# A change to a kernel

A Trainium2 kernel in raw Bass. Each change is traced through the code before it is run; then its result is given, and at the end why.

## The inputs

From the reference program:

~~~python
kernel_name = 'mk_macaron_d1_jaxref_r8_d968ab'
_drawn_inputs = setup_inputs
def setup_inputs(seed: int=0):
    np.random.seed(seed)
    _w = jnp.asarray
    def _L0_attn_setup():
        import jax, jax.numpy as jnp
        import numpy as np
        D_MODEL = 128
        N_HEADS = 4
        N_KV_HEADS = 2
        HEAD_DIM = D_MODEL // N_HEADS
        N_REP = N_HEADS // N_KV_HEADS
        EPS_RMS = 1e-06
        EPS_NORM = 1e-12
        def _rmsnorm(x, w):
            var = jnp.mean(jnp.square(x), axis=-1, keepdims=True)
            return x * jax.lax.rsqrt(var + EPS_RMS) * w
        def _l2norm(x):
            n = jnp.sqrt(jnp.sum(jnp.square(x), axis=-1, keepdims=True))
            return x / jnp.maximum(n, EPS_NORM)
        key = jax.random.key(seed)
        ks = jax.random.split(key, 8)
        B, L = (2, 512)
        s = 0.02
        return {'x': jax.random.normal(ks[0], (B, L, D_MODEL), dtype=jnp.float32), 'norm_w': jnp.ones((D_MODEL,), dtype=jnp.float32), 'Wq': jax.random.normal(ks[1], (D_MODEL, N_HEADS * HEAD_DIM), dtype=jnp.float32) * s, 'Wk': jax.random.normal(ks[2], (D_MODEL, N_KV_HEADS * HEAD_DIM), dtype=jnp.float32) * s, 'Wv': jax.random.normal(ks[3], (D_MODEL, N_KV_HEADS * HEAD_DIM), dtype=jnp.float32) * s, 'Wo': jax.random.normal(ks[4], (N_HEADS * HEAD_DIM, D_MODEL), dtype=jnp.float32) * s, 'gate': jnp.asarray(0.1, dtype=jnp.float32), 'log_temperature': jnp.asarray(np.log(10.0), dtype=jnp.float32)}
    _L0_attn_in = _L0_attn_setup()
    def _L0_ffn_setup():
        import jax, jax.numpy as jnp
        import numpy as np
        DIM = 128
        HIDDEN = 384
        SCALE = 1.0 / 127.0
        def _dequant(w_int, dtype):
            return w_int.astype(dtype) * jnp.asarray(SCALE, dtype)
        key = jax.random.key(seed)
        k_x, k_g, k_u, k_d = jax.random.split(key, 4)
        x = jax.random.normal(k_x, (4, 256, DIM), dtype=jnp.float32)
        w_gate = jax.random.randint(k_g, (HIDDEN, DIM), -127, 128, dtype=jnp.int32)
        w_up = jax.random.randint(k_u, (HIDDEN, DIM), -127, 128, dtype=jnp.int32)
        w_down = jax.random.randint(k_d, (DIM, HIDDEN), -127, 128, dtype=jnp.int32)
        return {'x': x, 'w_gate': w_gate, 'w_up': w_up, 'w_down': w_down}
    _L0_ffn_in = _L0_ffn_setup()
    _d = {'L0_attn_x': _L0_attn_in['x'], 'L0_attn_norm_w': _L0_attn_in['norm_w'], 'L0_attn_Wq': _L0_attn_in['Wq'], 'L0_attn_Wk': _L0_attn_in['Wk'], 'L0_attn_Wv': _L0_attn_in['Wv'], 'L0_attn_Wo': _L0_attn_in['Wo'], 'L0_attn_gate': _L0_attn_in['gate'], 'L0_attn_log_temperature': _L0_attn_in['log_temperature'], 'L0_ffn_w_gate': _L0_ffn_in['w_gate'], 'L0_ffn_w_up': _L0_ffn_in['w_up'], 'L0_ffn_w_down': _L0_ffn_in['w_down']}
    _x0 = _d['L0_attn_x']
    _d['L0_attn_x'] = jax.random.normal(jax.random.fold_in(jax.random.key(seed), 1), (8, 1024, 128), dtype=_x0.dtype)
    del _x0
    return _d
def setup_inputs(seed=0):
    import zlib
    import numpy as np
    out = dict(_drawn_inputs(seed))
    spreads = {'L0_attn_norm_w': (1.0, 0.6)}
    factors = {'L0_attn_Wq': 64.0, 'L0_attn_Wk': 64.0, 'L0_attn_Wv': 64.0, 'L0_attn_Wo': 64.0}
    for name, (base, spread) in spreads.items():
        noise = np.random.default_rng([zlib.crc32(name.encode()), seed]).standard_normal(out[name].shape)
        drawn = base * np.exp(spread * noise) if base else spread * noise
        out[name] = jnp.asarray(drawn.astype(out[name].dtype))
    for name, factor in factors.items():
        out[name] = (out[name] * factor).astype(out[name].dtype)
    return out
~~~

## The kernel

This version passes the check below. Parts that the changes do not touch are left out, as marked.

~~~python
import concourse.bass as bass
from concourse import mybir
from contextlib import ExitStack
dt = mybir.dt
ALU = mybir.AluOpType
ACT = mybir.ActivationFunctionType
AXX = mybir.AxisListType.X
def macaron_kernel(nc, x, norm_w, wq, wk, wv, wo, gate, log_temp, w_gate, w_up, w_down, out):
    f32, f16, bf16, i32 = dt.float32, dt.float16, dt.bfloat16, dt.int32
    P = 128
    B, L, D = x.shape
    HID = w_gate.shape[0]
    NJ = HID // P
    DQ, DK = wq.shape[1], wk.shape[1]
    HD = 32
    NH, NKV = DQ // HD, DK // HD
    NQK = NH + NKV
    TPC = 4
    CH = TPC * P
    NT = B * L // P
    NC = NT // TPC
    TPB = L // P
    QCS = L // CH
    LN_EPS, RMS_EPS, L2_MIN = 1e-5, 1e-6, 1e-12
    QSCALE = 64.0
    MASKED = -3e38
# ... lines 27 to 29 left out
    with ctx:
        def sb(name, shape, d=f32):
            return ctx.enter_context(nc.sbuf_tensor(name, shape, d))
        def sem(name):
            return ctx.enter_context(nc.semaphore(name))
        X = sb("X", [P, NT, D])
# ... lines 36 to 41 left out
        one = sb("one", [P, TPC])
# ... lines 43 to 46 left out
        WT = sb("WT", [P, 2, 3 * NJ, P], f16)
        qkvo = sb("qkvo", [P, DQ + 2 * DK + D])
        QKVO = sb("QKVO", [P, 2, DQ + 2 * DK + D], f16)
        NQKV = DQ + 2 * DK
# ... lines 51 to 67 left out
        MV = [sb(f"MV{i}", [P, TPC, 2]) for i in range(2)]
        RS = [sb(f"RS{i}", [P, TPC]) for i in range(2)]
        XN = [sb(f"XN{i}", [P, TPC, P]) for i in range(2)]
        XS = [sb(f"XS{i}", [P, 2, TPC, P], f16) for i in range(2)]
        XT = [sb(f"XT{i}", [P, 2, CH], f16) for i in range(2)]
        SG = [sb(f"SG{i}", [P, CH]) for i in range(NJ)]
        H = [sb(f"H{i}", [P, CH]) for i in range(NJ)]
        HH = [sb(f"HH{i}", [P, NJ, CH], f16) for i in range(2)]
        HL = [sb(f"HL{i}", [P, NJ, CH], f16) for i in range(2)]
        rv = sb("rv", [P, TPC])
        RMS = sb("RMS", [P, TPC])
        A1 = sb("A1", [P, TPC])
        B1 = sb("B1", [P, TPC])
        SQ = sb("SQ", [P, TPC, NQK * HD])
        SS = [sb(f"SS{i}", [P, TPC, NQK]) for i in range(2)]
        R = [sb(f"R{i}", [P, TPC, NQK]) for i in range(2)]
        QN = sb("QN", [P, TPC, NQK, HD])
        ST = sb("ST", [P, TPC, NQK, 4, HD], f16)
        QT = [sb(f"QT{i}", [P, NH, L], f16) for i in range(2)]
        KT = [sb(f"KT{i}", [P, NKV, L], f16) for i in range(2)]
        V = [sb(f"V{i}", [P, TPB, NQKV]) for i in range(2)]
        PT = [sb(f"PT{i}", [P, NH, CH]) for i in range(2)]
        PVS = sb("PVS", [P, 2, CH])
        RD = sb("RD", [P, CH])
        bridge = sb("bridge", [P, 1])
        ON = sb("ON", [P, CH])
        OH = sb("OH", [P, CH], f16)
        OL = sb("OL", [P, CH], f16)
        bank = [ctx.enter_context(nc.psum_tensor(f"bank{i}", [P, 2, CH], f32)) for i in range(4)]
        GU = bank[0:2]
        XP = bank[2][:, 0, :].bitcast(f16).rearrange("p (s n) -> p s n", s=2)
        DN = [bank[3][:, i, :].rearrange("p (t d) -> p t d", t=TPC) for i in range(2)]
        SP_ = bank[0:2]
        PVD = bank[2][:, :, :]
        MB = [bank[3][:, i, :] for i in range(2)]
        s_xl = [sem(f"s_xl{i}") for i in range(2)]
        s_xin = [sem(f"s_xin{i}") for i in range(2)]
        (s_w, s_wo_in, s_one, s_wready, s_wprep, s_wt, s_wpe, s_kact, s_const) = [sem("s_" + n) for n in (
            "w", "wo_in", "one", "wready", "wprep", "wt", "wpe", "kact", "const")]
        (s_stat, s_rstd, s_xn, s_xh, s_xp, s_xt, s_gu, s_silu, s_h, s_hh, s_hl, s_dn,
         s_res, s_out) = [sem("s_" + n) for n in (
            "stat", "rstd", "xn", "xh", "xp", "xt", "gu", "silu", "h", "hh", "hl", "dn",
            "res", "out")]
        (a_stat, a_rstd, a_coef, a_xn, a_y, a_xh, a_xl, a_sq, a_ss, a_r, a_qn, a_hi, a_h2, a_lo, a_full,
         a_free, a_cp, a_s, a_exp, a_pv, a_pvc, a_rd, a_on, a_oh, a_ol) = [sem("a_" + n) for n in (
            "stat", "rstd", "coef", "xn", "y", "xh", "xl", "sq", "ss", "r", "qn", "hi", "h2", "lo",
            "full", "free", "cp", "s", "exp", "pv", "pvc", "rd", "on", "oh", "ol")]
        block = ctx.enter_context(nc.Block())
        def drive(eng, step, n, head, tail):
            for i in range(head):
                step(i, i)
            with eng.Fori(0, (n - head - tail) // 2) as it:
                for u in range(2):
                    step(head + u, it * 2 + (head + u))
            for i in range(n - tail, n):
                step(i, i)
        def tiles(c):
            return X[:, bass.ds(c * TPC, TPC), :] if not isinstance(c, int) else \
                X[:, c * TPC:(c + 1) * TPC, :]
        def tile(c, t):
            if isinstance(c, int):
                return X[:, c * TPC + t, :]
            return X[:, bass.ds(c * TPC + t, 1), :].rearrange("p t d -> p (t d)")
        def ffn_x_lo(e, k, c, ph):
            e.wait_ge(s_xh, c + NC * ph + 1)
            e.tensor_tensor(XS[k % 2][:, 1, :, :], XN[k % 2][:, :, :], XS[k % 2][:, 0, :, :],
                            ALU.subtract).then_inc(s_xl[k % 2], 2)
        def ffn_dve(e, ph):
            def stats(k, c):
                if ph == 0:
                    e.wait_ge(s_xin[k % 2], (c - k % 2) * 8 + 16)
                g = c + NC * ph
                if k >= 1 or ph:
                    e.wait_ge(s_stat, 2 * g)
                for t in range(TPC):
                    i = e.bn_stats(bns[:, t, :], tile(c, t))
                i.then_inc(s_stat, 1)
            def aggregate(k, c):
                for t in range(TPC):
                    i = e.bn_aggr(MV[k % 2][:, t, :], bns[:, t, :])
                i.then_inc(s_stat, 1)
            def normalise(k, c):
                g = c + NC * ph
                e.wait_ge(s_rstd, 2 * g + 2)
                if k >= 2 or ph:
                    e.wait_ge(s_xl[k % 2], g - k % 2)
                for t in range(TPC):
                    i = e.tensor_scalar(XN[k % 2][:, t, :], tile(c, t), MV[k % 2][:, t, 0:1],
                                        RS[k % 2][:, t:t + 1], ALU.subtract, ALU.mult)
                i.then_inc(s_xn, 1)
            def hidden(k, c, j):
                n = (c + NC * ph) * NJ + j
                q = (k * NJ + j) % 2
                e.wait_ge(s_silu, n + 1)
                if k >= 1 or ph:
                    e.wait_ge(s_hh, n - NJ + 1)
                    e.wait_ge(s_hl, n - NJ + 1)
                e.scalar_tensor_tensor(H[j][:, :], SG[j][:, :], k_isilu[:, 0:1], GU[q][:, 1, :],
                                       ALU.mult, ALU.mult).then_inc(s_h, 1)
            def residual(k, c):
                e.wait_ge(s_dn, c + NC * ph + 1)
                e.scalar_tensor_tensor(tiles(c), DN[k % 2], k_ffn[:, 0:1], tiles(c),
                                       ALU.mult, ALU.add).then_inc(s_res, 1)
            def step(k, c):
                if k + 3 < NC:
                    e.wait_ge(s_stat, 2 * (c + 3 + NC * ph) + 1)
                if k + 2 < NC:
                    normalise(k + 2, c + 2)
                if k + 3 < NC:
                    aggregate(k + 3, c + 3)
                hidden(k, c, 0)
                hidden(k, c, 1)
                if k + 2 < NC and k % 2:
                    ffn_x_lo(e, k + 2, c + 2, ph)
                if k >= 2:
                    residual(k - 2, c - 2)
                hidden(k, c, 2)
                if k + 4 < NC:
                    stats(k + 4, c + 4)
# ... lines 187 to 198 left out
        def ffn_pool(e, ph):
            def rstd(k, c):
                g = c + NC * ph
                e.wait_ge(s_stat, 2 * g + 2)
                if k >= 2 or ph:
                    e.wait_ge(s_xn, g - 1)
                e.tensor_tensor(RS[k % 2][:, :], MV[k % 2][:, :, 1], eps_ln[:, :], ALU.add)\
                    .then_inc(s_rstd, 1)
                e.wait_ge(s_rstd, 2 * g + 1)
                e.tensor_tensor(RS[k % 2][:, :], RS[k % 2][:, :], nhalf[:, 0:TPC], ALU.pow)\
                    .then_inc(s_rstd, 1)
            def h_lo(k, c, j):
                n = (c + NC * ph) * NJ + j
                e.wait_ge(s_hh, n + 1)
                e.tensor_tensor(HL[k % 2][:, j, :], H[j][:, :], HH[k % 2][:, j, :],
                                ALU.subtract).then_inc(s_hl, 1)
            def step(k, c):
                if k >= 1:
                    h_lo(k - 1, c - 1, 1)
                    h_lo(k - 1, c - 1, 2)
                if k + 2 < NC and not k % 2:
                    ffn_x_lo(e, k + 2, c + 2, ph)
                if k + 3 < NC:
                    rstd(k + 3, c + 3)
                h_lo(k, c, 0)
# ... lines 224 to 230 left out
        def ffn_act(e, ph):
            def x_hi(k, c):
                g = c + NC * ph
                e.wait_ge(s_xn, g + 1)
                if k >= 2 or ph:
                    e.wait_ge(s_xp, g - 1)
                e.activation(XS[k % 2][:, 0, :, :], XN[k % 2][:, :, :], ACT.Copy).then_inc(s_xh, 1)
            def xt_out(k, c):
                e.wait_ge(s_xp, c + NC * ph + 1)
                e.activation(XT[k % 2][:, :, :], XP, ACT.Copy).then_inc(s_xt, 1)
            def silu(k, c, j):
                n = (c + NC * ph) * NJ + j
                q = (k * NJ + j) % 2
                e.wait_ge(s_gu, n + 1)
                if k >= 1 or ph:
                    e.wait_ge(s_h, n - NJ + 1)
                e.activation(SG[j][:, :], GU[q][:, 0, :], ACT.Silu, scale=k_silu[:, 0:1])\
                    .then_inc(s_silu, 1)
            def h_hi(k, c, j):
                n = (c + NC * ph) * NJ + j
                e.wait_ge(s_h, n + 1)
                if j == 0 and (k >= 2 or ph):
                    e.wait_ge(s_dn, c + NC * ph - 1)
                e.activation(HH[k % 2][:, j, :], H[j][:, :], ACT.Copy)\
                    .then_inc(s_hh, 1)
            def step(k, c):
                if k >= 1:
                    h_hi(k - 1, c - 1, 2)
                silu(k, c, 0)
                if k + 2 < NC:
                    x_hi(k + 2, c + 2)
                silu(k, c, 1)
                h_hi(k, c, 0)
                silu(k, c, 2)
                if k + 1 < NC:
                    xt_out(k + 1, c + 1)
                h_hi(k, c, 1)
# ... lines 268 to 272 left out
        def ffn_pe(e, ph, low):
            def x_t(k, c):
                g = c + NC * ph
                e.wait_ge(s_xl[k % 2], g - k % 2 + 2)
                if k >= 1 or ph:
                    e.wait_ge(s_xt, g)
                for part in range(2):
                    for t in range(TPC):
                        i = e.transpose(XP[:, part, t * P:(t + 1) * P], XS[k % 2][:, part, t, :],
                                        ident16[:, :])
                i.then_inc(s_xp, 1)
# ... lines 284 to 296 left out
            def down(k, c):
# ... lines 298 to 309 left out
                i.then_inc(s_dn, 1)
            def step(k, c):
                for j in range(NJ):
                    gate_up(k, c, j)
                    if j == 1 and k + 1 < NC:
                        x_t(k + 1, c + 1)
                if k >= 1:
                    down(k - 1, c - 1)
            x_t(0, 0)
            drive(e, step, NC, 4, 4)
            down(NC - 1, NC - 1)
        groups = [(qc, i) for qc in range(QCS) for i in range(TPC * (qc + 1))]
        NG = len(groups)
        G0 = TPC
        USES = {2: [("x", 0)], 3: [("qkv", 0, 0), ("qkv", 0, 1), ("x", 1)],
                4: [("qkv", 1, 0), ("qkv", 1, 1)], 5: [("wo", 1)],
                7: [("t", 0, 0), ("t", 0, 1)], 8: [("t", 0, 2), ("wo", 0)],
                10: [("t", 1, 0), ("t", 1, 1)], 11: [("t", 1, 2)]}
        FIRST = [("x", 0), ("qkv", 0, 0), ("qkv", 0, 1), ("x", 1), ("qkv", 1, 0), ("qkv", 1, 1)] + \
                [("t", h, j) for h in range(2) for j in range(3)]
        def uses_in(k, g):
            return [u for u in USES.get(g, [])
                    if not (u[0] != "wo" and k == B - 1) and not (u == ("wo", 1) and k == 0)]
        seq = [(None, u) for u in FIRST] + [(k, u) for k in range(B) for g in range(NG)
                                            for u in uses_in(k, g)] + [(B, ("wo", 1))]
        reads = {a_cp: 0, a_free: 0}
        USE = {}
        for n, (k, u) in enumerate(seq):
            s = a_cp if u[0] == "qkv" else a_free
            reads[s] += 1
            USE[k, u] = (n, s, reads[s])
        PER = {a_cp: 4, a_free: 10, a_full: 14}
        def at_batch(s, k, b, v):
            return v if k is None or isinstance(b, int) else v + (b - k) * PER[s]
        def await_full(e, k, b, u):
            n = USE[k, u][0]
            e.wait_ge(a_full, at_batch(a_full, k, b, n + 1))
            return MB[n % 2]
        def await_read(e, k, b, u):
            n, s, v = USE[k, u]
            e.wait_ge(s, at_batch(s, k, b, v))
        def width(g):
            qc, i = groups[g]
            return CH - max(0, i - TPC * qc) * P
        def att_pe(e):
            def scores(k, b, g, hp):
# ... lines 356 to 358 left out
                G = b * NG + g
                if k * NG + g >= 1:
                    e.wait_ge(a_exp, 2 * G + hp - 1)
                if hp == 0 and i == 0:
                    u = ("t", qc, 2)
                    await_read(e, *((k - 1, b - 1) if k else (None, None)), u)
                diag = i >= TPC * qc
                for h in range(2):
# ... lines 367 to 374 left out
            def weigh(k, b, g):
                qc, i = groups[g]
                n = width(g)
                G = b * NG + g
                e.wait_ge(a_exp, 2 * G + 2)
                if i == 0 and k * QCS + qc >= 1:
                    e.wait_ge(a_pvc, b * QCS + qc)
                done = i >= TPC * qc
                for h in range(NH):
                    v0 = DQ + DK + HD * (h // 2)
                    e.matmul(PVD[HD * h:HD * h + HD, 0, CH - n:CH], V[k % 2][:, i, v0:v0 + HD],
                             PT[g % 2][:, h, 0:n], start=i == 0, stop=done, skip_group_check=True)
                for h in range(NH):
                    i_ = e.matmul(PVD[HD * h:HD * h + HD, 1, CH - n:CH], ones32[:, :],
                                  PT[g % 2][:, h, 0:n], start=i == 0, stop=done,
                                  skip_group_check=True)
                i_.then_inc(a_pv, 1)
            def use(k, b, u):
                rb = 0 if k is None else b + 1 if u[0] != "wo" else b - u[1]
                n = USE[k, u][0]
                q = n % 2
                if n >= 2:
                    pk, pu = seq[n - 2]
                    if k is None or isinstance(b, int):
                        await_read(e, pk, pk, pu)
                    else:
                        await_read(e, pk, b + (pk - k), pu)
                m16 = MB[q].bitcast(f16)
                if u[0] == "x":
                    half = u[1]
                    e.wait_ge(a_xl, rb * 2 + half + 1)
                    for part in range(2):
                        for t in range(TPC):
                            i_ = e.transpose(m16[:, (part * TPC + t) * P:(part * TPC + t + 1) * P],
                                             XS[half][:, part, t, :], ident16[:, :])
                elif u[0] == "qkv":
                    half = u[1]
                    await_read(e, k, b, ("x", half))
                    for t in range(2):
                        tt = 2 * u[2] + t
                        for a, (xp, wp) in enumerate([(0, 0), (1, 0), (0, 1)]):
                            i_ = e.matmul(MB[q][:, t * NQKV:(t + 1) * NQKV],
                                          XT[half][:, xp, tt * P:(tt + 1) * P],
                                          QKVO[:, wp, 0:NQKV], start=a == 0, stop=a == 2)
                elif u[0] == "t":
                    e.wait_ge(a_lo, rb * 2 + u[1] + 1)
                    e.wait_ge(a_h2, rb * 2 + u[1] + 1)
                    for h in range(2):
                        for t in range(TPC):
                            i_ = e.transpose(
                                m16[:, (h * TPC + t) * P:(h * TPC + t + 1) * P],
                                ST[:, t, 2 * u[2] + h, :, :].rearrange("p s d -> p (s d)"),
                                ident16[:, :])
                else:
                    e.wait_ge(a_ol, rb * 2 + u[1] + 1)
                    for t in range(TPC):
                        for a, (o_, wp) in enumerate([(OH, 0), (OL, 0), (OH, 1)]):
                            i_ = e.matmul(MB[q][:, t * P:(t + 1) * P], o_[:, t * P:(t + 1) * P],
                                          QKVO[:, wp, NQKV:], start=a == 0, stop=a == 2)
                i_.then_inc(a_full, 1)
            for u in FIRST:
                use(None, None, u)
            scores(0, 0, 0, 0)
            scores(0, 0, 0, 1)
            def step(k, b):
                for g in range(NG):
                    if g + 1 < NG:
                        scores(k, b, g + 1, 0)
                        scores(k, b, g + 1, 1)
                    elif k + 1 < B:
                        scores(k + 1, b + 1, 0, 0)
                        scores(k + 1, b + 1, 0, 1)
                    weigh(k, b, g)
                    for u in uses_in(k, g):
                        use(k, b, u)
            drive(e, step, B, 1, 1)
            use(B, B, ("wo", 1))
        def att_act(e):
            def exps(k, b, g):
                n = width(g)
                G = b * NG + g
                for hp in range(2):
                    e.wait_ge(a_s, 2 * G + hp + 1)
                    if hp == 0 and k * NG + g >= 2:
                        e.wait_ge(a_pv, G - 1)
                    e.activation(PT[g % 2][:, 2 * hp:2 * hp + 2, 0:n], SP_[hp][:, :, 0:n], ACT.Exp,
                                 scale=k_exp[:, 0:1]).then_inc(a_exp, 1)
            def x_hi(m, half):
                e.wait_ge(a_xn, m + 1)
                e.activation(XS[half][:, 0, :, :], XN[half][:, :, :], ACT.Copy).then_inc(a_xh, 1)
            def qkv_out(kk, m, k, b, half):
                for c in range(2):
                    src = await_full(e, k, b, ("qkv", half, c))
                    t0 = half * TPC + 2 * c
                    e.activation(V[kk % 2][:, t0:t0 + 2, :], src.rearrange("p (t n) -> p t n", t=2),
                                 ACT.Copy).then_inc(a_cp, 1)
                await_read(e, k, b, ("qkv", half, 1))
                t0 = half * TPC
                if not (isinstance(m, int) and m < 1):
                    e.wait_ge(a_ss, 2 * m - 1)
                e.activation(SQ[:, :, :], V[kk % 2][:, t0:t0 + TPC, 0:DQ + DK], ACT.Square)\
                    .then_inc(a_sq, 1)
            def stack_hi(m):
                e.wait_ge(a_qn, m + 1)
                e.activation(ST[:, :, :, 0, :], QN[:, :, :, :], ACT.Copy).then_inc(a_hi, 1)
            def o_hi(m):
                e.wait_ge(a_on, m + 1)
                e.activation(OH[:, :], ON[:, :], ACT.Copy).then_inc(a_oh, 1)
            def pv_out(m, G, first=False):
                e.wait_ge(a_pv, G)
                if not first:
                    e.wait_ge(a_on, m)
                e.activation(PVS[:, :, :], PVD, ACT.Copy).then_inc(a_pvc, 1)
            for half in range(2):
                x_hi(half, half)
            for half in range(2):
                qkv_out(0, half, None, None, half)
            for half in range(2):
                stack_hi(half)
            exps(0, 0, 0)
            def step(k, b):
                m0 = 2 * (b + 1)
                for g in range(NG):
                    if g == 0 and k >= 1:
                        pv_out(b * 2 - 1, b * NG)
                    if g == G0:
                        pv_out(b * 2, b * NG + G0, k == 0)
                    if g + 1 < NG:
                        exps(k, b, g + 1)
                    elif k + 1 < B:
                        exps(k + 1, b + 1, 0)
                    if g == 4 and k >= 1:
                        o_hi(b * 2 - 1)
                    if g == 7:
                        o_hi(b * 2)
                    if k + 1 < B:
                        if g in (1, 2):
                            x_hi(m0 + g - 1, g - 1)
                        if g in (3, 5):
                            qkv_out(k + 1, m0 + (g == 5), k, b, int(g == 5))
                        if g in (6, 8):
                            stack_hi(m0 + (g == 8))
            drive(e, step, B, 1, 1)
            pv_out(B * 2 - 1, B * NG)
            o_hi(B * 2 - 1)
        def att_pool(e):
            def rstds(m, first):
                e.wait_ge(a_stat, 2 * m + 2)
                if not first:
                    e.wait_ge(a_xn, m)
                    e.wait_ge(a_y, m)
                e.tensor_tensor(rv[:, :], MV[0][:, :, 1], eps_ln[:, :], ALU.add).then_inc(a_coef, 1)
                e.wait_ge(a_coef, 5 * m + 1)
                e.tensor_tensor(RMS[:, :], rv[:, :], eps_rms[:, :], ALU.mult).then_inc(a_coef, 1)
                e.wait_ge(a_coef, 5 * m + 2)
                e.tensor_tensor(RMS[:, :], RMS[:, :], MV[0][:, :, 1], ALU.add)
                e.tensor_tensor(rv[:, :], rv[:, :], nhalf[:, 0:TPC], ALU.pow).then_inc(a_coef, 1)
                e.wait_ge(a_coef, 5 * m + 3)
                e.tensor_tensor(RMS[:, :], RMS[:, :], nhalf[:, 0:TPC], ALU.pow).then_inc(a_rstd, 1)
                e.tensor_tensor(A1[:, :], rv[:, :], one[:, :], ALU.add).then_inc(a_coef, 1)
                e.tensor_tensor(B1[:, :], rv[:, :], MV[0][:, :, 0], ALU.mult).then_inc(a_coef, 1)
            def x_lo(m, half):
                e.wait_ge(a_xh, m + 1)
                e.tensor_tensor(XS[half][:, 1, :, :], XN[half][:, :, :], XS[half][:, 0, :, :],
                                ALU.subtract).then_inc(a_xl, 1)
            def norms(m, half):
                e.wait_ge(a_ss, 2 * m + 2)
                if not (isinstance(m, int) and m < 2):
                    e.wait_ge(a_qn, m - 1)
                e.tensor_tensor(R[half][:, :, :], SS[half][:, :, :],
                                nhalf[:, :].rearrange("p (t h) -> p t h", t=TPC), ALU.pow)\
                    .then_inc(a_r, 1)
            def stack_lo(m):
                e.wait_ge(a_hi, m + 1)
                e.tensor_tensor(ST[:, :, 0:NH, 2, :], QN[:, :, 0:NH, :], ST[:, :, 0:NH, 0, :],
                                ALU.subtract)
                e.tensor_tensor(ST[:, :, NH:NQK, 1, :], QN[:, :, NH:NQK, :],
                                ST[:, :, NH:NQK, 0, :], ALU.subtract).then_inc(a_lo, 1)
            def o_lo(m):
                e.wait_ge(a_oh, m + 1)
                e.tensor_tensor(OL[:, :], ON[:, :], OH[:, :], ALU.subtract).then_inc(a_ol, 1)
            for half in range(2):
                rstds(half, half == 0)
                x_lo(half, half)
            norms(0, 0)
            norms(1, 1)
            stack_lo(0)
            stack_lo(1)
            def step(k, b):
                m0 = 2 * (b + 1)
                nxt = k + 1 < B
                if nxt:
                    rstds(m0, False)
                    x_lo(m0, 0)
                    rstds(m0 + 1, False)
                    x_lo(m0 + 1, 1)
                if k >= 1:
                    o_lo(b * 2 - 1)
                if nxt:
                    norms(m0, 0)
                    norms(m0 + 1, 1)
                    stack_lo(m0)
                o_lo(b * 2)
                if nxt:
                    stack_lo(m0 + 1)
            drive(e, step, B, 1, 1)
            o_lo(B * 2 - 1)
        def att_dve(e):
            def stats(m, c, first=False):
                if not first:
                    e.wait_ge(a_coef, 5 * m)
                    e.wait_ge(a_stat, 2 * m)
                for t in range(TPC):
                    i = e.bn_stats(bns[:, t, :], tile(c, t))
                i.then_inc(a_stat, 1)
                e.wait_ge(a_stat, 2 * m + 1)
                e.memset(bridge[:, :], 0.0)
                for t in range(TPC):
                    i = e.bn_aggr(MV[0][:, t, :], bns[:, t, :])
                i.then_inc(a_stat, 1)
            def normalise(m, c, half):
                e.wait_ge(a_rstd, m + 1)
                if not (isinstance(m, int) and m < 2):
                    e.wait_ge(a_xl, m - 1)
                for t in range(TPC):
                    i = e.tensor_scalar(XN[half][:, t, :], tile(c, t), MV[0][:, t, 0:1],
                                        RMS[:, t:t + 1], ALU.subtract, ALU.mult)
                i.then_inc(a_xn, 1)
            def add_norm(m, c):
                e.wait_ge(a_coef, 5 * m + 5)
                e.wait_ge(a_xn, m + 1)
                for t in range(TPC):
                    i = e.tensor_scalar(tile(c, t), tile(c, t), A1[:, t:t + 1], B1[:, t:t + 1],
                                        ALU.mult, ALU.subtract)
                i.then_inc(a_y, 1)
            def xt_out(k, b, half):
                src = await_full(e, k, b, ("x", half))
                e.tensor_copy(XT[half][:, :, :], src.bitcast(f16).rearrange("p (s n) -> p s n", s=2))\
                    .then_inc(a_free, 1)
            def sums(m, half):
                e.wait_ge(a_sq, m + 1)
                if not (isinstance(m, int) and m < 2):
                    e.wait_ge(a_r, m - 1)
                e.tensor_reduce(SS[half][:, :, :], SQ[:, :, :].rearrange("p t (h d) -> p t h d", d=HD),
                                AXX, ALU.add).then_inc(a_ss, 1)
                e.wait_ge(a_ss, 2 * m + 1)
                e.tensor_scalar(SS[half][:, :, :], SS[half][:, :, :], 1.0 / (QSCALE * QSCALE), k_lim[:, 0:1],
                                ALU.mult, ALU.max).then_inc(a_ss, 1)
            def unit(kk, m, half):
                e.wait_ge(a_r, m + 1)
                e.wait_ge(a_lo, m)
                t0 = half * TPC
                e.tensor_tensor(
                    QN[:, :, :, :],
                    V[kk % 2][:, t0:t0 + TPC, 0:DQ + DK].rearrange("p t (h d) -> p t h d", d=HD),
                    R[half][:, :, :].unsqueeze(3).to_broadcast([P, TPC, NQK, HD]), ALU.mult)\
                    .then_inc(a_qn, 1)
            def stack_hi2(m):
                e.wait_ge(a_hi, m + 1)
                e.tensor_copy(ST[:, :, 0:NH, 1, :], ST[:, :, 0:NH, 0, :])
                e.tensor_copy(ST[:, :, NH:NQK, 2, :], ST[:, :, NH:NQK, 0, :]).then_inc(a_h2, 1)
            def t_out(kk, k, b, half, j):
                src = await_full(e, k, b, ("t", half, j)).bitcast(f16)
                src = src.rearrange("p (h n) -> p h n", h=2)
                cols = slice(half * CH, half * CH + CH)
                dst = QT[kk % 2][:, 2 * j:2 * j + 2, cols] if j < 2 else KT[kk % 2][:, :, cols]
                e.tensor_copy(dst, src).then_inc(a_free, 1)
            def o_norm(m, first=False):
                e.wait_ge(a_pvc, m + 1)
                if not first:
                    e.wait_ge(a_ol, m)
                e.reciprocal(RD[:, :], PVS[:, 1, :]).then_inc(a_rd, 1)
                e.wait_ge(a_rd, m + 1)
                e.tensor_tensor(ON[:, :], PVS[:, 0, :], RD[:, :], ALU.mult).then_inc(a_on, 1)
            def wo_out(k, b, u, c):
                src = await_full(e, k, b, u).rearrange("p (t d) -> p t d", t=TPC)
                e.scalar_tensor_tensor(tiles(c), src, k_wo[:, 0:1], tiles(c), ALU.mult, ALU.add)\
                    .then_inc(a_free, 1)
            for half in range(2):
                stats(half, half, half == 0)
                normalise(half, half, half)
                add_norm(half, half)
                xt_out(None, None, half)
            sums(0, 0)
            sums(1, 1)
            for half in range(2):
                unit(0, half, half)
                stack_hi2(half)
                for j in range(3):
                    t_out(0, None, None, half, j)
            def step(k, b):
                m0 = (b + 1) * 2
                nxt = k + 1 < B
                if nxt:
                    stats(m0, m0)
                    normalise(m0, m0, 0)
                    add_norm(m0, m0)
                    stats(m0 + 1, m0 + 1)
                    normalise(m0 + 1, m0 + 1, 1)
                    xt_out(k, b, 0)
                    add_norm(m0 + 1, m0 + 1)
                    xt_out(k, b, 1)
                if k >= 1:
                    o_norm(b * 2 - 1)
                if nxt:
                    sums(m0, 0)
                    sums(m0 + 1, 1)
                if k >= 1:
                    wo_out(k, b, ("wo", 1), b * 2 - 1)
                if nxt:
                    unit(k + 1, m0, 0)
                    stack_hi2(m0)
                o_norm(b * 2, k == 0)
                if nxt:
                    for j in range(3):
                        t_out(k + 1, k, b, 0, j)
                    unit(k + 1, m0 + 1, 1)
                    stack_hi2(m0 + 1)
                wo_out(k, b, ("wo", 0), b * 2)
                if nxt:
                    for j in range(3):
                        t_out(k + 1, k, b, 1, j)
            drive(e, step, B, 1, 1)
            o_norm(B * 2 - 1)
            wo_out(B, B, ("wo", 1), B * 2 - 1)
        def at(v):
            return [[0, P], [1, 1]]
# ... lines 702 to 720 left out
        def _(e):
# ... lines 722 to 726 left out
            e.memset(eps_ln[:, :], LN_EPS)
            e.memset(eps_rms[:, :], RMS_EPS)
            e.memset(one[:, :], 1.0)
            e.memset(ST[:, :, :, 3, :], 0.0).then_inc(s_const, 1)
            e.wait_ge(s_const, 1)
            e.memset(ST[:, :, NH:NQK, 3, 0:1], 1.0)
            for m in (ident16, ident32):
                e.affine_select(out=m[:, :], in_=m[:, :], compare_op=ALU.not_equal, fill=1.0, base=0,
                                pattern=[[-1, P]], channel_multiplier=1)
            e.affine_select(out=causal[:, :], in_=causal[:, :], compare_op=ALU.is_ge, fill=MASKED,
                            base=0, pattern=[[1, P]], channel_multiplier=-1).then_inc(s_const, 1)
            ffn_pool(e, 0)
            att_pool(e)
            ffn_pool(e, 1)
        @block.scalar
        def _(e):
            e.dma_start(qkvo[:, 0:DQ], wq).then_inc(s_wo_in, 16)
            e.dma_start(qkvo[:, DQ:DQ + DK], wk).then_inc(s_wo_in, 16)
            e.dma_start(qkvo[:, DQ + DK:NQKV], wv).then_inc(s_wo_in, 16)
            e.dma_start(qkvo[:, NQKV:], wo).then_inc(s_wo_in, 16)
            e.dma_start(normw[:, :], norm_w.rearrange("(p a) -> p a", a=1)).then_inc(s_wo_in, 16)
            e.dma_start(gate_t[:, :], bass.AP(gate.tensor, 0, at(0))).then_inc(s_wo_in, 16)
# ... lines 749 to 756 left out
        def _(e):
            n = [0]
            def link(i):
                n[0] += 1
                i.then_inc(s_one, 1)
                e.wait_ge(s_one, n[0])
# ... lines 763 to 776 left out
            link(e.tensor_scalar(m4[:, 2:3].bitcast(i32), m4[:, 1:2].bitcast(i32), 0x7f800000, None,
                                 ALU.bitwise_and))
            e.tensor_scalar(m4[:, 3:4], m4[:, 2:3], 2.0, None, ALU.mult).then_inc(s_wprep, 1)
            e.wait_ge(s_wpe, 2)
            link(e.tensor_copy(pw[:, :], bank[1][:, 0, 0:4]))
# ... lines 782 to 792 left out
            link(e.tensor_reduce(lo1[:, :], bank[1][0:1, 1, 0:P], AXX, ALU.max))
            e.tensor_scalar(loflag[:, :], lo1[:, :], 0.0, None, ALU.is_gt).then_inc(s_wprep, 1)
            w16 = WT[:, :, :, :].rearrange("p s j n -> p (s j) n")
            for r in range(3):
# ... lines 797 to 814 left out
            e.tensor_scalar(k_exp[:, :], k_exp[:, :], 1.0 / (QSCALE * QSCALE), None, ALU.mult)\
                .then_inc(s_wready, 1)
            e.wait_ge(s_const, 2)
            ffn_dve(e, 0)
            att_dve(e)
            ffn_dve(e, 1)
        @block.tensor
        def _(e):
            e.wait_ge(s_const, 2)
            e.wait_ge(s_wprep, 1)
            e.matmul(bank[0][0:4, 0, 0:P], colmax[:, :], ident32[:, :], is_transpose=True,
# ... lines 826 to 840 left out
            def ffn(ph):
                with e.If(low > 0):
                    ffn_pe(e, ph, 1)
                with e.Else():
                    ffn_pe(e, ph, 0)
            ffn(0)
            e.wait_ge(s_res, NC)
            att_pe(e)
            await_read(e, B, B, ("wo", 1))
            ffn(1)
_INS = ["L0_attn_x", "L0_attn_norm_w", "L0_attn_Wq", "L0_attn_Wk", "L0_attn_Wv", "L0_attn_Wo",
        "L0_attn_gate", "L0_attn_log_temperature", "L0_ffn_w_gate", "L0_ffn_w_up", "L0_ffn_w_down"]
def kernel(**inputs):
# ... lines 854 to 858 left out
    for name in _INS:
# ... lines 860 to 863 left out
        args.append(nc.dram_tensor(f"in_{name}", a.shape, mybir.dt.from_np(a.dtype),
                                   kind="ExternalInput").ap())
    shape = arrays["in_L0_attn_x"].shape
    args.append(nc.dram_tensor("result", shape, mybir.dt.float32, kind="ExternalOutput").ap())
# ... lines 868 to 871 left out
~~~

## The check

Each version is built for the chip and then run in the instruction-level simulator with its race detector on. The run must end, and the outputs must be finite and agree with the reference within bounds. A version can fail by a data race, a semaphore race, a deadlock, NaN or inf, wrong values, a read of memory that it has not written, or a refusal by the build. The simulator fills memory that was never written with NaN and refuses most reads of bytes that still belong to an earlier tile.

## Change 1, to the kernel above

~~~diff
--- before.py
+++ after.py
@@ -76,8 +76,8 @@
         HL = [sb(f"HL{i}", [P, NJ, CH], f16) for i in range(2)]
         rv = sb("rv", [P, TPC])
         RMS = sb("RMS", [P, TPC])
-        A1 = sb("A1", [P, TPC])
-        B1 = sb("B1", [P, TPC])
+        A1 = [sb(f"A1{i}", [P, TPC]) for i in range(2)]
+        B1 = [sb(f"B1{i}", [P, TPC]) for i in range(2)]
         SQ = sb("SQ", [P, TPC, NQK * HD])
         SS = [sb(f"SS{i}", [P, TPC, NQK]) for i in range(2)]
         R = [sb(f"R{i}", [P, TPC, NQK]) for i in range(2)]
@@ -321,11 +321,11 @@
         groups = [(qc, i) for qc in range(QCS) for i in range(TPC * (qc + 1))]
         NG = len(groups)
         G0 = TPC
-        USES = {2: [("x", 0)], 3: [("qkv", 0, 0), ("qkv", 0, 1), ("x", 1)],
-                4: [("qkv", 1, 0), ("qkv", 1, 1)], 5: [("wo", 1)],
+        USES = {0: [("x", 0), ("x", 1)], 1: [("qkv", 0, 0), ("qkv", 0, 1)],
+                2: [("qkv", 1, 0), ("qkv", 1, 1)], 3: [("wo", 1)],
                 7: [("t", 0, 0), ("t", 0, 1)], 8: [("t", 0, 2), ("wo", 0)],
                 10: [("t", 1, 0), ("t", 1, 1)], 11: [("t", 1, 2)]}
-        FIRST = [("x", 0), ("qkv", 0, 0), ("qkv", 0, 1), ("x", 1), ("qkv", 1, 0), ("qkv", 1, 1)] + \
+        FIRST = [("x", 0), ("x", 1)] + [("qkv", h, c) for h in range(2) for c in range(2)] + \
                 [("t", h, j) for h in range(2) for j in range(3)]
         def uses_in(k, g):
             return [u for u in USES.get(g, [])
@@ -447,7 +447,7 @@
                     weigh(k, b, g)
                     for u in uses_in(k, g):
                         use(k, b, u)
-            drive(e, step, B, 1, 1)
+            drive(e, step, B, 1, 3)
             use(B, B, ("wo", 1))
         def att_act(e):
             def exps(k, b, g):
@@ -459,8 +459,10 @@
                         e.wait_ge(a_pv, G - 1)
                     e.activation(PT[g % 2][:, 2 * hp:2 * hp + 2, 0:n], SP_[hp][:, :, 0:n], ACT.Exp,
                                  scale=k_exp[:, 0:1]).then_inc(a_exp, 1)
-            def x_hi(m, half):
+            def x_hi(m, half, k, b):
                 e.wait_ge(a_xn, m + 1)
+                if m is not half:
+                    await_full(e, k, b, ("x", half))
                 e.activation(XS[half][:, 0, :, :], XN[half][:, :, :], ACT.Copy).then_inc(a_xh, 1)
             def qkv_out(kk, m, k, b, half):
                 for c in range(2):
@@ -486,9 +488,11 @@
                     e.wait_ge(a_on, m)
                 e.activation(PVS[:, :, :], PVD, ACT.Copy).then_inc(a_pvc, 1)
             for half in range(2):
-                x_hi(half, half)
+                x_hi(half, half, None, None)
             for half in range(2):
                 qkv_out(0, half, None, None, half)
+            for half in range(2):
+                x_hi(2 + half, half, None, None)
             for half in range(2):
                 stack_hi(half)
             exps(0, 0, 0)
@@ -503,26 +507,27 @@
                         exps(k, b, g + 1)
                     elif k + 1 < B:
                         exps(k + 1, b + 1, 0)
-                    if g == 4 and k >= 1:
+                    if g == 2 and k >= 1:
                         o_hi(b * 2 - 1)
-                    if g == 7:
+                    if g == 6:
                         o_hi(b * 2)
                     if k + 1 < B:
                         if g in (1, 2):
-                            x_hi(m0 + g - 1, g - 1)
-                        if g in (3, 5):
-                            qkv_out(k + 1, m0 + (g == 5), k, b, int(g == 5))
-                        if g in (6, 8):
+                            qkv_out(k + 1, m0 + (g == 2), k, b, int(g == 2))
+                        if g in (5, 8):
                             stack_hi(m0 + (g == 8))
-            drive(e, step, B, 1, 1)
+                    if k + 2 < B and g in (9, 10):
+                        x_hi(m0 + 2 + (g == 10), int(g == 10), k, b)
+            drive(e, step, B, 1, 3)
             pv_out(B * 2 - 1, B * NG)
             o_hi(B * 2 - 1)
         def att_pool(e):
-            def rstds(m, first):
+            def rstds(m, half, first=False):
                 e.wait_ge(a_stat, 2 * m + 2)
                 if not first:
                     e.wait_ge(a_xn, m)
-                    e.wait_ge(a_y, m)
+                if not (isinstance(m, int) and m < 2):
+                    e.wait_ge(a_y, m - 1)
                 e.tensor_tensor(rv[:, :], MV[0][:, :, 1], eps_ln[:, :], ALU.add).then_inc(a_coef, 1)
                 e.wait_ge(a_coef, 5 * m + 1)
                 e.tensor_tensor(RMS[:, :], rv[:, :], eps_rms[:, :], ALU.mult).then_inc(a_coef, 1)
@@ -531,8 +536,8 @@
                 e.tensor_tensor(rv[:, :], rv[:, :], nhalf[:, 0:TPC], ALU.pow).then_inc(a_coef, 1)
                 e.wait_ge(a_coef, 5 * m + 3)
                 e.tensor_tensor(RMS[:, :], RMS[:, :], nhalf[:, 0:TPC], ALU.pow).then_inc(a_rstd, 1)
-                e.tensor_tensor(A1[:, :], rv[:, :], one[:, :], ALU.add).then_inc(a_coef, 1)
-                e.tensor_tensor(B1[:, :], rv[:, :], MV[0][:, :, 0], ALU.mult).then_inc(a_coef, 1)
+                e.tensor_tensor(A1[half][:, :], rv[:, :], one[:, :], ALU.add).then_inc(a_coef, 1)
+                e.tensor_tensor(B1[half][:, :], rv[:, :], MV[0][:, :, 0], ALU.mult).then_inc(a_coef, 1)
             def x_lo(m, half):
                 e.wait_ge(a_xh, m + 1)
                 e.tensor_tensor(XS[half][:, 1, :, :], XN[half][:, :, :], XS[half][:, 0, :, :],
@@ -554,20 +559,18 @@
                 e.wait_ge(a_oh, m + 1)
                 e.tensor_tensor(OL[:, :], ON[:, :], OH[:, :], ALU.subtract).then_inc(a_ol, 1)
             for half in range(2):
-                rstds(half, half == 0)
+                rstds(half, half, half == 0)
                 x_lo(half, half)
             norms(0, 0)
             norms(1, 1)
             stack_lo(0)
             stack_lo(1)
+            for half in range(2):
+                rstds(2 + half, half)
+                x_lo(2 + half, half)
             def step(k, b):
                 m0 = 2 * (b + 1)
                 nxt = k + 1 < B
-                if nxt:
-                    rstds(m0, False)
-                    x_lo(m0, 0)
-                    rstds(m0 + 1, False)
-                    x_lo(m0 + 1, 1)
                 if k >= 1:
                     o_lo(b * 2 - 1)
                 if nxt:
@@ -577,7 +580,11 @@
                 o_lo(b * 2)
                 if nxt:
                     stack_lo(m0 + 1)
-            drive(e, step, B, 1, 1)
+                if k + 2 < B:
+                    for half in range(2):
+                        rstds(m0 + 2 + half, half)
+                        x_lo(m0 + 2 + half, half)
+            drive(e, step, B, 1, 3)
             o_lo(B * 2 - 1)
         def att_dve(e):
             def stats(m, c, first=False):
@@ -600,11 +607,11 @@
                     i = e.tensor_scalar(XN[half][:, t, :], tile(c, t), MV[0][:, t, 0:1],
                                         RMS[:, t:t + 1], ALU.subtract, ALU.mult)
                 i.then_inc(a_xn, 1)
-            def add_norm(m, c):
+            def add_norm(m, c, half):
                 e.wait_ge(a_coef, 5 * m + 5)
                 e.wait_ge(a_xn, m + 1)
                 for t in range(TPC):
-                    i = e.tensor_scalar(tile(c, t), tile(c, t), A1[:, t:t + 1], B1[:, t:t + 1],
+                    i = e.tensor_scalar(tile(c, t), tile(c, t), A1[half][:, t:t + 1], B1[half][:, t:t + 1],
                                         ALU.mult, ALU.subtract)
                 i.then_inc(a_y, 1)
             def xt_out(k, b, half):
@@ -653,7 +660,8 @@
             for half in range(2):
                 stats(half, half, half == 0)
                 normalise(half, half, half)
-                add_norm(half, half)
+                add_norm(half, half, half)
+            for half in range(2):
                 xt_out(None, None, half)
             sums(0, 0)
             sums(1, 1)
@@ -662,17 +670,15 @@
                 stack_hi2(half)
                 for j in range(3):
                     t_out(0, None, None, half, j)
+            for half in range(2):
+                stats(2 + half, 2 + half)
+                normalise(2 + half, 2 + half, half)
+                add_norm(2 + half, 2 + half, half)
             def step(k, b):
                 m0 = (b + 1) * 2
                 nxt = k + 1 < B
                 if nxt:
-                    stats(m0, m0)
-                    normalise(m0, m0, 0)
-                    add_norm(m0, m0)
-                    stats(m0 + 1, m0 + 1)
-                    normalise(m0 + 1, m0 + 1, 1)
                     xt_out(k, b, 0)
-                    add_norm(m0 + 1, m0 + 1)
                     xt_out(k, b, 1)
                 if k >= 1:
                     o_norm(b * 2 - 1)
@@ -686,15 +692,26 @@
                     stack_hi2(m0)
                 o_norm(b * 2, k == 0)
                 if nxt:
+                    unit(k + 1, m0 + 1, 1)
+                    stack_hi2(m0 + 1)
                     for j in range(3):
                         t_out(k + 1, k, b, 0, j)
-                    unit(k + 1, m0 + 1, 1)
-                    stack_hi2(m0 + 1)
                 wo_out(k, b, ("wo", 0), b * 2)
+                if k + 2 < B:
+                    stats(m0 + 2, m0 + 2)
+                    normalise(m0 + 2, m0 + 2, 0)
+                    stats(m0 + 3, m0 + 3)
                 if nxt:
-                    for j in range(3):
+                    for j in range(2):
                         t_out(k + 1, k, b, 1, j)
-            drive(e, step, B, 1, 1)
+                if k + 2 < B:
+                    normalise(m0 + 3, m0 + 3, 1)
+                if nxt:
+                    t_out(k + 1, k, b, 1, 2)
+                if k + 2 < B:
+                    add_norm(m0 + 2, m0 + 2, 0)
+                    add_norm(m0 + 3, m0 + 3, 1)
+            drive(e, step, B, 1, 3)
             o_norm(B * 2 - 1)
             wo_out(B, B, ("wo", 1), B * 2 - 1)
         def at(v):
~~~

### Trace

1. The diff, in order.
- A1 and B1 become pairs, one [P, TPC] buffer per half.
- USES and FIRST: both x transposes at g 0, qkv at g 1 and 2, wo 1 at g 3; FIRST issues x0, x1, then four qkv.
- The att_pe, att_act, att_pool and att_dve drives go from tail 1 to tail 3.
- att_act: x_hi gains an await_full on the x use. The prologue gains `x_hi(2 + half, half, None, None)` before the stack_hi loop. In step, o_hi, qkv_out and stack_hi move, and x_hi runs at g 9 and 10 for m0+2 and m0+3.
- att_pool: rstds takes half and waits a_y m-1. The prologue gains rstds and x_lo for 2 and 3 after stack_lo(1). The step does them for m0+2 and m0+3 at its end.
- att_dve: the prologue splits out xt_out and gains stats, normalise and add_norm for 2 and 3 after the unit, stack_hi2 and t_out loop. The step moves the same work one batch ahead.

2. Sizes and drive. B=8, L=1024, CH=512, so QCS=2, NG=4+8=12, NC=16. With head 1 and tail 3, `(n - head - tail) // 2` is 2: the loop covers b=1..4 and the tail b=5,6,7. The test `k + 2 < B` is true for trace k 1 and 2, and b reaches 4 at most, so m0+3 reaches 2·5+3=13. Tail b=5 gives m 14 and 15, the last tiles. No tile index leaves X. Two extra [P, 4] fp32 buffers cost 16 bytes each of data per partition, which is small growth.

3. Do the read counters still match the order of the readers? FIRST a_free: x0=1, x1=2, t=3..8. Batch 0: x0=9, x1=10, t00..t02=11..13, wo0=14, t10..t12=15..17. DVE in step(0): xt_out 0, xt_out 1, t_out half 0 three times, wo_out 0, t_out half 1 three times. The same order. Batch 1 adds wo 1 as 20, after the two x reads, and DVE places `wo_out(k, b, ("wo", 1), ...)` after both xt_out and before the t_out calls. For b=3, `at_batch` on the previous t11 gives 16+2·10=36; batch 2 has t11 at 36. Full uses are 14 a batch, even, so MB parity holds. The counts agree.

4. A1 and B1: can rstds(m) overwrite A1[half] before add_norm(m-2) has read it? `e.wait_ge(a_y, m - 1)` requires add_norms 0..m-2, so no. rv is still single. rstds(m) waits a_stat 2m+2, which stats(m) reaches only after `e.wait_ge(a_coef, 5 * m)`, hence after A1 and B1 of m-1.

5. MV[0] is single, and step now runs normalise(m0+2) followed by stats(m0+3). The bn_aggr there sits behind `e.wait_ge(a_stat, 2 * m + 1)`, the completion of a bn_stats issued after normalise on the VectorE queue, which the Trainium skill's TensorE page calls strict FIFO. Pool's B1 read is covered by the a_coef wait. No conflict remains.

6. XS in the steady state: x_hi(m0+2) writes XS[0] after `await_full(e, k, b, ("x", half))`, the transpose that read the previous contents. x_lo then waits a_xh m+1. XN is rewritten only after `e.wait_ge(a_xl, m - 1)`. The buffer hand-over is sound.

7. The prologue queues must now be run against each other, since the new x_hi calls stand in front of existing work. Who increments a_xn to 3? Only att_dve's normalise increments a_xn, once a call; the ffn uses s_xn. So a_xn=3 is normalise(2).

ACT order:
- x_hi(0): a_xn ≥ 1; x_hi(1): a_xn ≥ 2.
- qkv_out half 0, then half 1.
- x_hi(2): `e.wait_ge(a_xn, m + 1)` with m=2, so a_xn ≥ 3; x_hi(3): a_xn ≥ 4.
- stack_hi(0): a_qn ≥ 1, then increments a_hi to 1; stack_hi(1); exps(0, 0, 0).

DVE order:
- stats, normalise and add_norm for 0 and 1: a_xn = 2.
- xt_out 0 and 1, sums(0, 0), sums(1, 1).
- unit(0, 0, 0): a_r ≥ 1, a_lo ≥ 0; a_qn becomes 1.
- stack_hi2(0): `e.wait_ge(a_hi, m + 1)`, so a_hi ≥ 1.
- t_out three times, unit for half 1, stack_hi2(1), t_out three times.
- Only then stats(2), normalise(2).

8. Do these reach their waits? x0 and x1 are full once x_lo(0) and x_lo(1) have run, with a_xl at 2. xt_out brings a_free to 2. The qkv uses fill MB, ACT copies four times, a_cp=4, and Square gives a_sq=1. The second Square waits `a_ss` ≥ 2·1-1=1, which sums(0) supplies. Pool norms(0) and norms(1) follow and a_r reaches 2. ACT then stands at x_hi(2) with a_xn=2. DVE runs unit(0), a_qn=1, and stands at stack_hi2(0) with a_hi=0. Pool stands in stack_lo(0) at `e.wait_ge(a_hi, m + 1)`, also a_hi ≥ 1. PE stands at t00, waiting a_lo and a_h2.

9. Could anything release this? a_hi has a single incrementer, `.then_inc(a_hi, 1)` in stack_hi, later in the ACT stream than the blocked x_hi(2). a_xn ≥ 3 has a single source, normalise(2), later in the DVE stream than the blocked stack_hi2(0). Each engine executes its own stream, so neither later instruction can be reached. The test `if m is not half` comes after the a_xn wait and does not skip it. The cycle is closed: ACT x_hi(2) → DVE normalise(2) → DVE stack_hi2(0) → ACT stack_hi(0) → ACT x_hi(2). It needs no timing and no data value. In the earlier code ACT's prologue held only x_hi(0) and x_hi(1) before stack_hi, so a_xn ≥ 2 sufficed.

10. Remaining places, briefly. add_norm(m0+3) waits a_coef 5m+5 and a_xn m+1, both issued earlier in step order. Step's DVE normalise(m0+3) needs rstds(m0+3), which Pool reaches after x_lo(m0+2), released by ACT at g 9; DVE has issued the half 1 t_out calls for j 0 and 1 before it. The bodies of scores and down are partly left out and gate_up's wholly, but none of their lines increments a_hi or a_xn.

11. Weighing: sizes, counters and buffer reuse hold on what is printed. One fault is certain on every schedule, and it lies in the attention prologue, ahead of any new steady-state work: ACT waits for a_xn 3 while DVE waits for a_hi 1. The forecast is that the run does not end; ACT, DVE, Pool and PE all stop before the first attention batch.

Verdict before the run: it deadlocks (chance of passing: 2 in 100).

### Result

The version deadlocked.

~~~text
DeadlockException: Deadlock detected!
simulate(): machine quiescent with 14 timeline(s) still parked — deadlock:
  Core 0: ACT waits for DVE, DVE waits for ACT.
  The program has branches, so an instruction said to be still to come may never run.
  Core 0: ACT is stuck at I-1140 (EventSemaphore, just before kernel.py:466): a_xn (Sem130) is 2 and must be >= 3. DVE I-2922 (TensorScalarPtr, kernel.py:607) would add 1, but comes 26 instructions after I-2885, where DVE is stuck; 9 more instructions would add to it.
  Core 0: DVE is stuck at I-2885 (TensorCopy, kernel.py:641): a_hi (Sem138) is 0 and must 
~~~

## Trying a fix

Steps 7 to 9 found it: ACT, at a_xn 2 of 3, is x_hi(2); DVE, at a_hi 0 in a cut line, is stack_hi2(0). stack_hi must precede x_hi(2). Likewise misplaced, DVE's `unit(k + 1, m0 + 1, 1)` before half 0's t_out lets ST be overwritten before t02 reads it.

~~~diff
--- before.py
+++ after.py
@@ -493,7 +493,7 @@
                 qkv_out(0, half, None, None, half)
             for half in range(2):
+                stack_hi(half)
+            for half in range(2):
                 x_hi(2 + half, half, None, None)
-            for half in range(2):
-                stack_hi(half)
             exps(0, 0, 0)
             def step(k, b):
@@ -693,8 +693,8 @@
                 o_norm(b * 2, k == 0)
                 if nxt:
+                    for j in range(3):
+                        t_out(k + 1, k, b, 0, j)
                     unit(k + 1, m0 + 1, 1)
                     stack_hi2(m0 + 1)
-                    for j in range(3):
-                        t_out(k + 1, k, b, 0, j)
                 wo_out(k, b, ("wo", 0), b * 2)
                 if k + 2 < B:
~~~

ACT can now raise a_hi to 2, so DVE passes stack_hi2(1) and reaches normalise(2) and normalise(3). In step, a_qn for m0+1 follows all half 0 t_out calls, so stack_hi can no longer overwrite ST before t02. The a_free order stays x, wo 1, t, wo 0, t. The main risk is the new tail of step, where normalise(m0+3) sits between t_out calls; traced through ACT g 9 and 10 it shows no cycle. Chance of passing: 85 in 100.

The patched version passed the check.

The run confirms that the attention prologue no longer deadlocks and that the patched version passes, though it was not run on a chip. The patch cures the fault. It gives up part of the change: half 1's unit and stack_hi2 again follow half 0's t_out calls. "stack_hi must precede x_hi(2)" is too strong: moving stats and normalise for 2 and 3 ahead of stack_hi2(0) on DVE, with rstds for 2 and 3 ahead of stack_lo(0) on Pool, could also break the circle, though no run tried it. Moving those for 2 alone would not do, since x_hi(3) would then close the same circle. The try's trace through ACT g 9 and 10 rests on scores, whose lines that raise a_s are left out. No run tested the ST hunk alone.

## Why change 1 failed

A wait never ends when every increment that could still satisfy it lies, in in-order streams, behind waits that only an instruction after this wait can release; the rule comes from the code and the message. Before the change, ACT's prologue awaited no normalise placed behind DVE's stack_hi2 loop. A chip would hang too; the Trainium skill's page on debugging hangs lists unsatisfiable semaphore waits as a cause.

The trace in hindsight. The forecast was right, and steps 7 to 9 decided it.

One clause of step 11 is false: "buffer reuse hold on what is printed". With one ST, the change made step run unit and stack_hi2 for m0+1 before the t_out calls of half 0. The transpose ("t", 0, 2) waits for the a_free of ("t", 0, 0), which came after `stack_hi2(m0 + 1)`, so it would read ST already overwritten by half 1, while Pool's stack_lo(m0+1) might still be writing. In the first kernel unit(m0+1) stood after those t_out calls, and the patched version puts it back there. No run showed this fault: the deadlock comes first, and the patch mended both together.

To carry over. When work with a wait, such as a prefetch for the next item, is put into an in-order stream, check that the increments it awaits do not lie, on other engines, behind waits that only a later instruction of this stream can satisfy. Where a reorder moves a producer ahead of a drain, check the single buffer that the drain had protected.
